# A change to a kernel

A Trainium2 kernel in raw Bass. Each change is traced through the code before it is run; then its result is given, and at the end why.

## The inputs

From the reference program:

~~~python
kernel_name = 'mk_cond_resid_d1_seqx_r2_f48a25'
_drawn_inputs = setup_inputs
def setup_inputs(seed: int=0):
    np.random.seed(seed)
    _w = jnp.asarray
    def _rec_inputs():
        import jax
        import jax.numpy as jnp
        _rk = jax.random.key(seed)
        x = -7.109e-05 + 0.9999 * jax.random.normal(jax.random.fold_in(_rk, 1), (128, 128, 512), jnp.float32)
        _lenS = 128 - jax.random.randint(jax.random.fold_in(_rk, 7), (128,), 0, max(1, 128 // 4) + 1, jnp.int32)
        _lenS2 = 128 - jax.random.randint(jax.random.fold_in(_rk, 8), (128,), 0, max(1, 128 // 4) + 1, jnp.int32)
        itok_B_0_8 = jax.random.randint(jax.random.fold_in(_rk, 11), (128,), 0, 9, jnp.int32)
        return (x, itok_B_0_8)
    x, itok_B_0_8 = _rec_inputs()
    def _L0_cond_setup():
        import jax, jax.numpy as jnp
        import numpy as np
        LN_EPS = 1e-05
        key = jax.random.key(seed)
        ks = jax.random.split(key, 8)
        B, S, H, A, L = (32, 1024, 512, 128, 10)
        return {'hidden_states': jax.random.normal(ks[0], (B, S, H), dtype=jnp.float32), 'language_ids': jax.random.randint(ks[1], (B,), 0, L, dtype=jnp.int64), 'W1': jax.random.normal(ks[2], (L, H, A), dtype=jnp.float32) * (1.0 / np.sqrt(H)), 'b1': jnp.zeros((L, A), dtype=jnp.float32), 'W2': jax.random.normal(ks[3], (L, A, H), dtype=jnp.float32) * (1.0 / np.sqrt(A)), 'b2': jnp.zeros((L, H), dtype=jnp.float32), 'gamma': jnp.ones((L, H), dtype=jnp.float32), 'beta': jnp.zeros((L, H), dtype=jnp.float32)}
    _L0_cond_all = _L0_cond_setup()
    _L0_cond_in = {k: v for k, v in _L0_cond_all.items() if k in ('W1', 'b1', 'W2', 'b2', 'gamma', 'beta')}
    del _L0_cond_all
    return {'x': x, 'itok_B_0_8': itok_B_0_8, 'L0_cond_W1': _L0_cond_in['W1'], 'L0_cond_b1': _L0_cond_in['b1'], 'L0_cond_W2': _L0_cond_in['W2'], 'L0_cond_b2': _L0_cond_in['b2'], 'L0_cond_gamma': _L0_cond_in['gamma'], 'L0_cond_beta': _L0_cond_in['beta']}
def setup_inputs(seed=0):
    import zlib
    import numpy as np
    out = dict(_drawn_inputs(seed))
    spreads = {'L0_cond_b1': (0.0, 0.1),
     'L0_cond_b2': (0.0, 0.1),
     'L0_cond_gamma': (1.0, 0.2),
     'L0_cond_beta': (0.0, 0.1)}
    factors = {}
    for name, (base, spread) in spreads.items():
        noise = np.random.default_rng([zlib.crc32(name.encode()), seed]).standard_normal(out[name].shape)
        drawn = base * np.exp(spread * noise) if base else spread * noise
        out[name] = jnp.asarray(drawn.astype(out[name].dtype))
    for name, factor in factors.items():
        out[name] = (out[name] * factor).astype(out[name].dtype)
    return out
~~~

## The kernel

This version passes the check below.

~~~python
from contextlib import ExitStack
import concourse.bass as bass
from concourse import mybir
F32 = mybir.dt.float32
F32R = mybir.dt.float32r
BF16 = mybir.dt.bfloat16
I32 = mybir.dt.int32
ALU = mybir.AluOpType
ACT = mybir.ActivationFunctionType
LN_EPS = 1e-5
UNROLL = 16
PAIRS = UNROLL // 2
Y_BANKS = 4
LAG = 4
START_LAG = 7
H_SLOTS = 16
H_T_SLOTS = 4
B2_BY_POOL = (1, 5, 9, 13)
B2_LATE = 2
W2_SLOTS = 3
NORM_LAG = 4
def build(nc, x, ids, w1, b1, w2, b2, gamma, beta, out):
    B, S, H = x.shape
    L, _, A = w1.shape
    C = H // 128
    TURNS = B // UNROLL
    W_CHUNKS = 5
    LC = L // W_CHUNKS
    X_AFTER_W2 = (1, 3)
    HIGH_BY_DVE, HIGH_BY_POOL, HIGH_BY_ACT = (0, 2, 3, 4), (1,), ()
    assert S == 128 and A == 128 and H == 512 and B % UNROLL == 0 and TURNS > 2
    x_pairs = x.rearrange("(n b) s h -> s n b h", b=2)
    out_pairs = out.rearrange("(n b) s h -> s n b h", b=2)
    with ExitStack() as ctx:
        def sb(name, shape, dt):
            return ctx.enter_context(nc.sbuf_tensor(name, shape, dt))
        def psum(name, shape, dt):
            return ctx.enter_context(nc.psum_tensor(name, shape, dt))
        def sem(name):
            return ctx.enter_context(nc.semaphore(name))
        w1_all = sb("w1_all", [128, L, C, A], F32)
        w2_stage = sb("w2_stage", [128, W2_SLOTS, LC, H], F32)
        w2_high = sb("w2_high", [128, L, H], F32R)
        w2_low = sb("w2_low", [128, L, H], F32R)
        gamma_all = sb("gamma_all", [128, L, H], F32)
        b2_all = sb("b2_all", [128, L, H], F32)
        x_b2 = sb("x_b2", [128, 2, H], F32)
        beta_all = sb("beta_all", [128, L, H], F32)
        b1_all = sb("b1_all", [128, L], F32)
        rows = sb("rows", [3 * L, H], F32)
        cut = sb("cut", [128, 3, H], BF16)
        parts = sb("parts", [128, H], BF16)
        pick_row = sb("pick_row", [128, 3 * L], BF16)
        pick = sb("pick", [128, 3 * L, 128], BF16)
        identity = sb("identity", [128, 128], F32)
        ids_raw = sb("ids_raw", [1, B], I32)
        ids_fix = sb("ids_fix", [1, 2, B], F32)
        lang_ids = sb("lang_ids", [1, B], I32)
        eps = sb("eps", [128, 1], F32)
        x_io = sb("x_io", [128, UNROLL, H], F32)
        x_T = sb("x_T", [128, 2, C, S], F32)
        h_rows = sb("h_rows", [128, 2, A], F32)
        h_T = sb("h_T", [128, H_T_SLOTS, S], F32)
        h_high = sb("h_high", [128, H_SLOTS, S], F32R)
        h_low = sb("h_low", [128, H_SLOTS, S], F32R)
        squares = cut
        row_sum = sb("row_sum", [128, UNROLL], F32)
        mean = sb("mean", [128, UNROLL], F32)
        sq_sum = sb("sq_sum", [128, UNROLL], F32)
        table_load = sb("table_load", [128, 1], F32)
        std = sb("std", [128, UNROLL], F32)
        rstd = sb("rstd", [128, UNROLL], F32)
        ps_T = [psum(f"ps_T{i}", [128, C, S], F32) for i in range(2)]
        ps_h = psum("ps_h", [128, H], F32)
        ps_hT = psum("ps_hT", [128, H], F32)
        ps_y = [psum(f"ps_y{i}", [128, H], F32) for i in range(Y_BANKS)]
        s_ids = sem("s_ids")
        s_b1 = sem("s_b1")
        s_rows = sem("s_rows")
        s_b2 = sem("s_b2")
        x_b2_ready = sem("x_b2_ready")
        s_w1 = sem("s_w1")
        s_w2 = [sem(f"s_w2_{n}") for n in range(W_CHUNKS)]
        w2_high_ready = [sem(f"w2_high_ready{n}") for n in range(W_CHUNKS)]
        w2_low_ready = sem("w2_low_ready")
        x_loaded = [sem(f"x_loaded{i}") for i in range(PAIRS)]
        ids_step = sem("ids_step")
        ids_ready = sem("ids_ready")
        set_ready = sem("set_ready")
        parts_zero = sem("parts_zero")
        identity_ready = sem("identity_ready")
        pick_step = sem("pick_step")
        pick_ready = sem("pick_ready")
        cut_step = sem("cut_step")
        parts_ready = sem("parts_ready")
        spread = sem("spread")
        spread_act = sem("spread_act")
        spread_dve = sem("spread_dve")
        x_beta_ready = sem("x_beta_ready")
        x_turned = sem("x_turned")
        x_T_ready = sem("x_T_ready")
        h_summed = sem("h_summed")
        h_rows_ready = sem("h_rows_ready")
        h_turned = sem("h_turned")
        h_high_ready = sem("h_high_ready")
        h_T_ready = sem("h_T_ready")
        h_low_ready = sem("h_low_ready")
        adapted = sem("adapted")
        y_ready = sem("y_ready")
        squared = sem("squared")
        scaled = sem("scaled")
        out_ready = sem("out_ready")
        mean_ready = sem("mean_ready")
        std_ready = sem("std_ready")
        rstd_ready = sem("rstd_ready")
        stored = [sem(f"stored{i}") for i in range(PAIRS)]
        block = ctx.enter_context(nc.Block())
        def langs_of(engine, t, n):
            return nc.values_load_multi_w_load_instructions(
                lang_ids[0:1, bass.ds(t, n)], engines=[engine.engine], min_val=0, max_val=L - 1,
                skip_runtime_bounds_check_because="VectorE keeps lang_ids within the tables")[1]
        def seconds_done(j, first, last):
            if j < 0:
                return 0 if first else j - LAG + 1
            if first:
                return max(0, min(j - LAG, (j - START_LAG) * 3 // 2) + 1)
            if last:
                return min(j, j - LAG + 1 + (j + 1) // (UNROLL // (LAG - 1)))
            return j - LAG + 1
        def seconds(j, first, last):
            return range(seconds_done(j - 1, first, last), seconds_done(j, first, last))
        LEFT = B - seconds_done(UNROLL - 1, False, True) - (TURNS - 1) * UNROLL
        LEFT_NORMS = B - seconds_done(UNROLL - 2, False, True) - (TURNS - 1) * UNROLL
        def h_bank(bank, j, early):
            if early and j % 2 == 1:
                bank = ps_y[2 if bank is ps_h else 3]
            return bank[:, 0:128]
        def spread_to(n):
            return (gamma_all if n < L else beta_all)[:, n % L, :]
        def b2_by_pool(j, first):
            return j in B2_BY_POOL[B2_LATE if first else 0:]
        def b2_slot(j):
            return B2_BY_POOL.index(j) % 2
        def b2_count(i, j):
            return i * len(B2_BY_POOL) + B2_BY_POOL.index(j) + 1 - B2_LATE
        def w2_chunk(table, n):
            return table[:, n * LC:(n + 1) * LC, :]
        def of_lang(table, lang):
            return table[:, bass.ds(lang, 1), :].rearrange("p o h -> p (o h)")
        def all_turns(engine, turn):
            turn(0, True, False)
            with engine.Fori(1, TURNS - 1) as i:
                turn(i, False, False)
            turn(TURNS - 1, False, True)
        @block.sync
        def _(sp):
            sp.dma_start(ids_raw[:, :], ids.rearrange("(a b) -> a b", a=1)).then_inc(s_ids, 16)
            for k, table in enumerate((b2, gamma, beta)):
                sp.dma_start(rows[k * L:(k + 1) * L, :], table).then_inc(s_rows, 16)
            def first_x(k):
                sp.dma_start(x_io[:, 2 * k:2 * k + 2, :], x_pairs[:, k, :, :]).then_inc(x_loaded[k], 16)
            def load_w2(n):
                if n >= W2_SLOTS:
                    sp.wait_ge(w2_low_ready, n - W2_SLOTS + 1)
                sp.dma_start(w2_stage[:, n % W2_SLOTS, :, :], w2[n * LC:(n + 1) * LC].rearrange("l a h -> a l h"))\
                    .then_inc(s_w2[n], 16)
            first_x(0)
            for n in range(W_CHUNKS):
                langs = slice(n * LC, (n + 1) * LC)
                sp.dma_start(w1_all[:, langs, :, :], w1[langs].rearrange("l (c p) a -> p l c a", p=128)).then_inc(s_w1, 16)
                if n == 1:
                    sp.wait_ge(parts_zero, 1)
                    for k in range(3):
                        sp.wait_ge(cut_step, 2 * k + 1)
                        sp.dma_start(parts[32 * k:32 * k + 3 * L, :], cut[0:3 * L, k, :]).then_inc(parts_ready, 16)
            first_x(1)
            for n in range(W_CHUNKS):
                load_w2(n)
                if n in X_AFTER_W2:
                    first_x(2 + X_AFTER_W2.index(n))
            for k in range(2 + len(X_AFTER_W2), PAIRS):
                first_x(k)
            sp.dma_start(b2_all[:, :, :], b2.partition_broadcast(128)).then_inc(s_b2, 16)
            def store_pair(i, k):
                sp.wait_ge(out_ready, i * UNROLL + 2 * k + 2)
                sp.dma_start(out_pairs[:, bass.ds(i * PAIRS + k, 1), :, :].rearrange("s o b h -> s (o b) h"),
                             x_io[:, 2 * k:2 * k + 2, :]).then_inc(stored[k], 16)
            def load_pair(i, k):
                sp.wait_ge(stored[k], 16 * i)
                sp.dma_start(x_io[:, 2 * k:2 * k + 2, :],
                             x_pairs[:, bass.ds(i * PAIRS + k, 1), :, :].rearrange("s o b h -> s (o b) h"))\
                    .then_inc(x_loaded[k], 16)
            def turn(i, first, last):
                for k in range(PAIRS):
                    if last and k == PAIRS - 1:
                        for b in range(2):
                            sp.wait_ge(out_ready, B - 1 + b)
                            sp.dma_start(out[B - 2 + b], x_io[:, UNROLL - 2 + b, :]).then_inc(stored[k], 16)
                        continue
                    store_pair(i, k)
                    if k == 0 and not first:
                        load_pair(i, PAIRS - 1)
                    elif k > 0 and not last:
                        load_pair(i + 1, k - 1)
            all_turns(sp, turn)
            for k in range(PAIRS):
                sp.wait_ge(stored[k], 16 * (TURNS + (k == PAIRS - 1)))
        @block.gpsimd
        def _(pool):
            nc.gpsimd.memset(parts[:, :], 0.0).then_inc(parts_zero, 1)
            nc.gpsimd.memset(identity[:, :], 0.0).then_inc(set_ready, 1)
            nc.gpsimd.memset(pick_row[:, :], 0.0).then_inc(set_ready, 1)
            nc.gpsimd.memset(eps[:, :], LN_EPS).then_inc(set_ready, 1)
            pool.wait_ge(set_ready, 3)
            for g in range(3):
                nc.gpsimd.affine_select(out=pick_row[:, :], in_=pick_row[:, :], compare_op=ALU.not_equal, fill=1.0,
                                        base=-32 * g, pattern=[[-1, 3 * L]], channel_multiplier=1).then_inc(pick_step, 1)
                pool.wait_ge(pick_step, g + 1)
            nc.gpsimd.affine_select(out=identity[:, :], in_=identity[:, :], compare_op=ALU.not_equal, fill=1.0,
                                    base=0, pattern=[[-1, 128]], channel_multiplier=1).then_inc(identity_ready, 1)
            def low_h(t, j):
                pool.wait_ge(h_high_ready, t + 1)
                pool.wait_ge(h_T_ready, t + 1)
                nc.gpsimd.tensor_tensor(h_low[:, j % H_SLOTS, :], h_T[:, j % H_T_SLOTS, :],
                                        h_high[:, j % H_SLOTS, :].bitcast(F32), ALU.subtract).then_inc(h_low_ready, 1)
            pool.wait_ge(ids_ready, 1)
            for n in HIGH_BY_POOL:
                pool.wait_ge(s_w2[n], 16)
                nc.gpsimd.tensor_copy(w2_chunk(w2_high, n), w2_stage[:, n % W2_SLOTS, :, :]).then_inc(w2_high_ready[n], 1)
            pool.wait_ge(spread_act, L)
            pool.wait_ge(spread_dve, L)
            def add_beta(t, j, lang):
                pool.wait_ge(y_ready, t + 1)
                nc.gpsimd.tensor_tensor(x_io[:, j, :], x_io[:, j, :], of_lang(beta_all, lang), ALU.add)\
                    .then_inc(x_beta_ready, 1)
            def add_b2(t, j, lang, fresh):
                if not fresh:
                    pool.wait_ge(y_ready, t - 7)
                nc.gpsimd.tensor_tensor(x_b2[:, b2_slot(j), :], x_io[:, j, :], of_lang(b2_all, lang), ALU.add)\
                    .then_inc(x_b2_ready, 1)
            def turn(i, first, last):
                behind = 0 if first else LAG + 1
                langs = langs_of(pool, i * UNROLL - behind, UNROLL - 1 + behind)
                for j in range(UNROLL):
                    t = i * UNROLL + j
                    if not (first and j == 0):
                        low_h(t - 1, (j - 1) % UNROLL)
                    if b2_by_pool(j - 1, first):
                        if first:
                            pool.wait_ge(s_b2, 16)
                        add_b2(t - 1, j - 1, langs[j - 1 + behind], first)
                    for u in seconds(j - 1, first, last):
                        add_beta(i * UNROLL + u, u % UNROLL, langs[u + behind])
            all_turns(pool, turn)
            low_h(B - 1, UNROLL - 1)
            langs = langs_of(pool, B - LEFT_NORMS, LEFT_NORMS)
            for k in range(LEFT_NORMS, 0, -1):
                add_beta(B - k, UNROLL - k, langs[LEFT_NORMS - k])
        @block.scalar
        def _(act):
            act.dma_start(b1_all[:, :], b1.rearrange("l a -> a l"), allow_slow_non_contiguous=True).then_inc(s_b1, 16)
            act.wait_ge(set_ready, 3)
            nc.scalar.activation(table_load[:, :], eps[:, :], ACT.Sqrt, bias=eps[:, 0:1])
            act.wait_ge(pick_step, 3)
            for k in (1, 2, 0):
                nc.scalar.copy(pick[:, k * L:(k + 1) * L, :],
                               pick_row[:, k * L:(k + 1) * L].unsqueeze(2).broadcast_to([128, L, 128])).then_inc(pick_ready, 1)
            act.wait_ge(ids_ready, 1)
            first_langs = langs_of(act, 0, UNROLL - 1)
            for n in range(0, 2 * L, 2):
                act.wait_ge(spread, n + 1)
                nc.scalar.copy(spread_to(n), ps_y[n % Y_BANKS][:, :]).then_inc(spread_act, 1)
            def copy_x_T(t, j, fresh):
                act.wait_ge(x_turned, t + 1)
                if not fresh:
                    act.wait_ge(h_summed, t - 1)
                nc.scalar.copy(x_T[:, j % 2, :, :], ps_T[j % 2][:, :, :]).then_inc(x_T_ready, 1)
            def copy_h(t, j, early):
                act.wait_ge(h_summed, t + 1)
                nc.scalar.copy(h_rows[:, j % 2, :], h_bank(ps_h, j, early)).then_inc(h_rows_ready, 1)
            def relu(t, j, lang, fresh, early):
                act.wait_ge(h_turned, t + 1)
                if not fresh:
                    act.wait_ge(adapted, t - H_SLOTS + 1)
                if not (fresh and j < H_T_SLOTS):
                    act.wait_ge(h_low_ready, t - H_T_SLOTS + 1)
                bias = b1_all[:, bass.ds(lang, 1)]
                nc.scalar.activation(h_high[:, j % H_SLOTS, :], h_bank(ps_hT, j, early), ACT.Relu, bias=bias).then_inc(h_high_ready, 1)
                nc.scalar.activation(h_T[:, j % H_T_SLOTS, :], h_bank(ps_hT, j, early), ACT.Relu, bias=bias).then_inc(h_T_ready, 1)
            def square(t, j):
                act.wait_ge(y_ready, t + 1)
                nc.scalar.activation(squares[:, j % 2, :], ps_y[j % Y_BANKS][:, :], ACT.Square, scale=-float(H),
                                     bias=row_sum[:, j:j + 1], accum_out=sq_sum[:, j:j + 1]).then_inc(squared, 1)
            def root(t, j):
                act.wait_ge(squared, t + 1)
                nc.scalar.activation(std[:, j - 1:j + 1], sq_sum[:, j - 1:j + 1], ACT.Sqrt, scale=float(H) ** -3,
                                     bias=eps[:, 0:1]).then_inc(std_ready, 1)
            def turn(i, first, last):
                behind = 0 if first else 1
                langs = first_langs if first else langs_of(act, i * UNROLL - behind, UNROLL - 1 + behind)
                for j in range(UNROLL):
                    t = i * UNROLL + j
                    early = first and j < START_LAG
                    if not early:
                        relu(t - 1, (j - 1) % UNROLL, langs[j - 1 + behind], first, first and j - 1 < START_LAG)
                    if not (last and j == UNROLL - 1):
                        copy_x_T(t + 1, (j + 1) % UNROLL, first and j < 1)
                    copy_h(t, j, early)
                    if early and j > 0:
                        relu(t - 1, j - 1, langs[j - 1], True, True)
                    if first and j + 1 in HIGH_BY_ACT:
                        high_w2(j + 1)
                    for u in seconds(j - 1, first, last):
                        norm_sums(i * UNROLL + u, u % UNROLL)
            def high_w2(n):
                act.wait_ge(s_w2[n], 16)
                nc.scalar.copy(w2_chunk(w2_high, n), w2_stage[:, n % W2_SLOTS, :, :]).then_inc(w2_high_ready[n], 1)
            def norm_sums(t, j):
                square(t, j)
                if j % 2 == 1:
                    root(t, j)
            act.wait_ge(s_b1, 16)
            copy_x_T(0, 0, True)
            all_turns(act, turn)
            relu(B - 1, UNROLL - 1, langs_of(act, B - 1, 1)[0], False, False)
            for k in range(LEFT_NORMS, 0, -1):
                norm_sums(B - k, UNROLL - k)
        @block.tensor
        def _(pe):
            def turn_x(t, i, j):
                if j % 2 == 0:
                    pe.wait_ge(x_loaded[j // 2], 16 * (i + 1))
                for c in range(C):
                    last = nc.tensor.transpose(ps_T[j % 2][:, c, :], x_io[:, j, c * 128:(c + 1) * 128], identity[:, :])
                last.then_inc(x_turned, 1)
            def first_product(t, j, lang, early):
                pe.wait_ge(x_T_ready, t + 1)
                for c in range(C):
                    last = nc.tensor.matmul(h_bank(ps_h, j, early), x_T[:, j % 2, c, :],
                                            w1_all[:, bass.ds(lang, 1), c, :].rearrange("p o a -> p (o a)"),
                                            start=(c == 0), stop=(c == C - 1))
                last.then_inc(h_summed, 1)
            def turn_h(t, j, early):
                pe.wait_ge(h_rows_ready, t + 1)
                nc.tensor.transpose(h_bank(ps_hT, j, early), h_rows[:, j % 2, :], identity[:, :]).then_inc(h_turned, 1)
            def second_product(t, j, lang, fresh, early):
                h = j % H_SLOTS
                if not fresh:
                    pe.wait_ge(out_ready, t - Y_BANKS + 1)
                bank = ps_y[j % Y_BANKS][:, :]
                with_b2 = not b2_by_pool(j, early)
                if with_b2:
                    nc.tensor.matmul(bank, of_lang(pick, lang), parts[:, :], start=True, stop=False)
                pe.wait_ge(h_high_ready, t + 1)
                nc.tensor.matmul(bank, h_high[:, h, :], of_lang(w2_high, lang), start=not with_b2, stop=False)
                nc.tensor.matmul(bank, h_high[:, h, :], of_lang(w2_low, lang), start=False, stop=False)
                pe.wait_ge(h_low_ready, t + 1)
                nc.tensor.matmul(bank, h_low[:, h, :], of_lang(w2_high, lang), start=False, stop=True)\
                    .then_inc(adapted, 1)
            def turn(i, first, last):
                behind = 0 if first else LAG
                langs = first_langs if first else langs_of(pe, i * UNROLL - behind, UNROLL + behind)
                for j in range(UNROLL):
                    t = i * UNROLL + j
                    early = first and j < START_LAG
                    if not early:
                        turn_h(t - 1, (j - 1) % UNROLL, first and j - 1 < START_LAG)
                    if not (last and j == UNROLL - 1):
                        turn_x(t + 1, i + (j + 1) // UNROLL, (j + 1) % UNROLL)
                    first_product(t, j, langs[j + behind], early)
                    if early and j > 0:
                        turn_h(t - 1, j - 1, True)
                    if first and j == START_LAG:
                        for n in range(W_CHUNKS):
                            pe.wait_ge(w2_high_ready[n], 1)
                        pe.wait_ge(w2_low_ready, W_CHUNKS)
                    for u in seconds(j, first, last):
                        second_product(i * UNROLL + u, u % UNROLL, langs[u + behind], first and u < Y_BANKS, first)
            pe.wait_ge(identity_ready, 1)
            turn_x(0, 0, 0)
            pe.wait_ge(ids_ready, 1)
            first_langs = langs_of(pe, 0, UNROLL)
            pe.wait_ge(parts_ready, 48)
            pe.wait_ge(pick_ready, 1)
            for n in range(2 * L):
                if n == L:
                    pe.wait_ge(pick_ready, 2)
                if n >= Y_BANKS:
                    pe.wait_ge(spread_dve if n % 2 else spread_act, (n - Y_BANKS) // 2 + 1)
                nc.tensor.matmul(ps_y[n % Y_BANKS][:, :], pick[:, L + n, :], parts[:, :], start=True, stop=True)\
                    .then_inc(spread, 1)
            pe.wait_ge(s_w1, 16 * W_CHUNKS)
            pe.wait_ge(spread_act, L)
            pe.wait_ge(spread_dve, L)
            pe.wait_ge(pick_ready, 3)
            all_turns(pe, turn)
            turn_h(B - 1, UNROLL - 1, False)
            langs = langs_of(pe, B - LEFT, LEFT)
            for k in range(LEFT, 0, -1):
                second_product(B - k, UNROLL - k, langs[LEFT - k], False, False)
        @block.vector
        def _(dve):
            dve.wait_ge(s_ids, 16)
            nc.vector.tensor_scalar(ids_fix[:, 0, :], ids_raw[:, :], 0.0, float(L), ALU.is_lt, ALU.mult).then_inc(ids_step, 1)
            dve.wait_ge(ids_step, 1)
            nc.vector.tensor_tensor(ids_fix[:, 1, :], ids_raw[:, :], ids_fix[:, 0, :], ALU.add).then_inc(ids_step, 1)
            dve.wait_ge(ids_step, 2)
            nc.vector.tensor_scalar(lang_ids[:, :], ids_fix[:, 1, :], 0.0, float(L - 1), ALU.max, ALU.min).then_inc(ids_ready, 1)
            dve.wait_ge(s_rows, 3 * 16)
            nc.vector.tensor_copy(cut[0:3 * L, 0, :], rows[:, :]).then_inc(cut_step, 1)
            dve.wait_ge(cut_step, 1)
            nc.vector.tensor_tensor(rows[:, :], rows[:, :], cut[0:3 * L, 0, :], ALU.subtract).then_inc(cut_step, 1)
            dve.wait_ge(cut_step, 2)
            nc.vector.tensor_copy(cut[0:3 * L, 1, :], rows[:, :]).then_inc(cut_step, 1)
            dve.wait_ge(cut_step, 3)
            nc.vector.tensor_tensor(rows[:, :], rows[:, :], cut[0:3 * L, 1, :], ALU.subtract).then_inc(cut_step, 1)
            dve.wait_ge(cut_step, 4)
            nc.vector.tensor_copy(cut[0:3 * L, 2, :], rows[:, :]).then_inc(cut_step, 1)
            for n in range(1, 2 * L, 2):
                dve.wait_ge(spread, n + 1)
                nc.vector.tensor_copy(spread_to(n), ps_y[n % Y_BANKS][:, :]).then_inc(spread_dve, 1)
            dve.wait_ge(spread_act, L)
            dve.wait_ge(spread_dve, L)
            for n in range(W_CHUNKS):
                if n in HIGH_BY_DVE:
                    dve.wait_ge(s_w2[n], 16)
                    nc.vector.tensor_copy(w2_chunk(w2_high, n), w2_stage[:, n % W2_SLOTS, :, :]).then_inc(w2_high_ready[n], 1)
                dve.wait_ge(w2_high_ready[n], 1)
                nc.vector.tensor_tensor(w2_chunk(w2_low, n), w2_stage[:, n % W2_SLOTS, :, :], w2_chunk(w2_high, n).bitcast(F32),
                                        ALU.subtract).then_inc(w2_low_ready, 1)
            dve.wait_ge(ids_ready, 1)
            def add_x(t, i, j, early):
                dve.wait_ge(adapted, t + 1)
                x_rows = x_io[:, j, :]
                if b2_by_pool(j, early):
                    dve.wait_ge(x_b2_ready, b2_count(i, j))
                    x_rows = x_b2[:, b2_slot(j), :]
                bank = ps_y[j % Y_BANKS][:, :]
                nc.vector.scalar_tensor_tensor(bank, bank, 1.0, x_rows, ALU.mult, ALU.add,
                                               accum_out=row_sum[:, j:j + 1]).then_inc(y_ready, 1)
            def means(t, j):
                dve.wait_ge(y_ready, t + 1)
                nc.vector.tensor_scalar(mean[:, j - 1:j + 1], row_sum[:, j - 1:j + 1], 1.0 / H, None, ALU.mult)\
                    .then_inc(mean_ready, 1)
            def invert(q, j):
                dve.wait_ge(std_ready, q + 1)
                nc.vector.reciprocal(rstd[:, j:j + 2], std[:, j:j + 2]).then_inc(rstd_ready, 1)
            def scale(t, q, j, lang):
                if j % 2 == 0:
                    dve.wait_ge(mean_ready, q + 1)
                    dve.wait_ge(squared, t + 2)
                bank = ps_y[j % Y_BANKS][:, :]
                nc.vector.scalar_tensor_tensor(bank, bank, mean[:, j:j + 1], of_lang(gamma_all, lang),
                                               ALU.subtract, ALU.mult).then_inc(scaled, 1)
            def finish(t, q, j):
                if j % 2 == 0:
                    dve.wait_ge(rstd_ready, q + 1)
                dve.wait_ge(scaled, t + 1)
                dve.wait_ge(x_beta_ready, t + 1)
                nc.vector.scalar_tensor_tensor(x_io[:, j, :], ps_y[j % Y_BANKS][:, :], rstd[:, j:j + 1],
                                               x_io[:, j, :], ALU.mult, ALU.add).then_inc(out_ready, 1)
            def step(i, j, langs, has_norm, has_means, has_sum, early=False):
                t = i * UNROLL + j
                late = (j - NORM_LAG) % UNROLL
                q = (i + (j - NORM_LAG) // UNROLL) * PAIRS + late // 2
                if has_norm:
                    if late % 2 == 0:
                        invert(q, late)
                        for b in range(2):
                            scale(t - NORM_LAG, q, late + b, langs[b])
                    finish(t - NORM_LAG, q, late)
                if has_means and j % 2 == 1:
                    means(t - 2, (j - 2) % UNROLL)
                if has_sum:
                    add_x(t - 1, i + (j - 1) // UNROLL, (j - 1) % UNROLL, early)
            def turn(i, first, last):
                behind = 0 if first else NORM_LAG
                langs = langs_of(dve, i * UNROLL - behind, UNROLL - NORM_LAG + behind)
                for j in range(UNROLL):
                    has_norm = not (first and j < NORM_LAG)
                    step(i, j, langs[j - NORM_LAG + behind:] if has_norm else None, has_norm,
                         not (first and j < 2), not (first and j == 0), first)
            all_turns(dve, turn)
            langs = langs_of(dve, B - NORM_LAG, NORM_LAG)
            for j in range(NORM_LAG):
                step(TURNS, j, langs[j:], True, j == 1, j == 0)
INPUTS = ["x", "itok_B_0_8", "L0_cond_W1", "L0_cond_b1", "L0_cond_W2", "L0_cond_b2", "L0_cond_gamma", "L0_cond_beta"]
def kernel(**inputs):
    import numpy as np
    import concourse.bacc as bacc
    from concourse.bass_utils import run_bass_kernel_spmd
    nc = bacc.Bacc("TRN2", target_bir_lowering=False, num_devices=1)
    arrays, args = {}, []
    for name in INPUTS:
        a = np.ascontiguousarray(inputs[name])
        arrays[f"in_{name}"] = a
        args.append(nc.dram_tensor(f"in_{name}", a.shape, mybir.dt.from_np(a.dtype), kind="ExternalInput").ap())
    out = nc.dram_tensor("out", inputs["x"].shape, F32, kind="ExternalOutput").ap()
    build(nc, *args, out)
    return run_bass_kernel_spmd(nc, [arrays], core_ids=[0]).results[0]["out"]
~~~

## The check

Each version is built for the chip and then run in the instruction-level simulator with its race detector on. The run must end, and the outputs must be finite and agree with the reference within bounds. A version can fail by a data race, a semaphore race, a deadlock, NaN or inf, wrong values, a read of memory that it has not written, or a refusal by the build. The simulator fills memory that was never written with NaN and refuses most reads of bytes that still belong to an earlier tile.

## Change 1, to the kernel above

~~~diff
--- before.py
+++ after.py
@@ -123,7 +123,7 @@
             if j < 0:
                 return 0 if first else j - LAG + 1
             if first:
-                return max(0, min(j - LAG, (j - START_LAG) * 3 // 2) + 1)
+                return max(0, min(j - LAG, (j - START_LAG) * 6 // 5) + 1)
             if last:
                 return min(j, j - LAG + 1 + (j + 1) // (UNROLL // (LAG - 1)))
             return j - LAG + 1
~~~

### Trace

1. One hunk. In `seconds_done`, the `first` branch's slope goes from `3 // 2` to `6 // 5`. It alters the ranges from `seconds(...)` in turn 0. On PE these drive `second_product` (banks `ps_y`, semaphore `adapted`), on ACT `norm_sums` (`squared`, `std_ready`), and on Pool `add_beta` (`x_beta_ready`). DVE's `step` does not use `seconds`.

2. Tabulate `max(0, min(j - 4, (j - 7) * k) + 1)` for turn 0. The old slope gives, for j=7..15: 1, 2, 4, 5, 7, 8, 10, 11, 12. The new slope gives, with (j-7)*6//5 = 0, 1, 2, 3, 4, 6, 7, 8, 9: 1, 2, 3, 4, 5, 7, 8, 9, 10. At j=6, -6//5 = -2, so the count is 0 in both. No range runs backwards, and no product starts before j=7.

3. Does the turn 0 to turn 1 boundary still join? In turn 1, j=0, PE uses `range(seconds_done(-1, False, False), seconds_done(0, False, False))` = range(-4, -3), so u=-4 and t=16-4=12. The old turn 0 ended at count 12, having done t=0..11, and joins exactly. The new one ends at 10, having done t=0..9. Products t=10 and t=11 are issued nowhere.

4. ACT and Pool use `seconds(j - 1, ...)`. Turn 0 ends at `seconds_done(14)`: old 11, new 9. Turn 1, j=0, takes `seconds(-1)` = range(-5, -4), so t=11. Items t=9 and t=10 are missing from `norm_sums` and `add_beta`.

5. Do early h banks still clear before products overwrite them? `h_bank` uses `ps_y[2]` and `ps_y[3]` for odd j below 7. New products 2 and 3 come at j=9 and j=10, no earlier than before. At j=9, `turn_h(8)` has waited for `h_rows_ready` >= 9, which places the copies of h(1), h(3) and h(5) before it. For `ps_y[3]`, product 3 waits `h_high_ready` >= 4, while the last early reader is `relu(5)`'s second activation, counted by `h_T_ready`. Product 3 also follows `turn_h(9)`, whose wait on copy_h(9) stands after relu(8) in the ACT stream, and ScalarE is strict FIFO; product 3 is only later than in the old schedule. No new overlap arises here.

6. Does turn 0 itself run through? `second_product(9)` at j=15 is not fresh and waits `out_ready` >= 6. DVE step 9 runs `finish(5)` (sixth increment) before `add_x(8)`. It needs `scale(4)` with `squared` >= 6, covered by square(5), and `x_beta_ready` >= 6, covered by Pool's add_beta(5). So product 9 is issued and `adapted` reaches 10.
ACT reaches square(8) and Pool reaches add_beta(8) at j=15. Both need `y_ready` >= 9, which needs `adapted` >= 9. That is met.

7. DVE step 10: late=6 gives `invert`, then `scale(6)` waiting `squared` >= 8, supplied by square(7). `finish(6)` makes `out_ready` 7. `add_x(9)` waits `adapted` >= 10, met, and `x_b2_ready` >= `b2_count(0, 9)` = 0+2+1-2 = 1, supplied by `add_b2(9)` at Pool j=10 without a y_ready wait.

8. DVE step 11: `finish(7)` waits `x_beta_ready` >= 8, available, and makes `out_ready` 8. `means(9)` waits `y_ready` >= 10, met. `add_x(10)` waits `adapted` >= 11.

9. Who supplies the eleventh `adapted`? Only the next `second_product`, which is t=12 in turn 1, j=0. It is not fresh and begins with `pe.wait_ge(out_ready, t - Y_BANKS + 1)` = 9. The ninth `out_ready` is `finish(8)` in DVE step 12, behind step 11's blocked `add_x(10)` on the same engine. PE waits for DVE and DVE waits for PE.

10. Can anything else break the cycle? `adapted` is incremented only in `second_product`, and `out_ready` only in `finish`. Before product 12, PE runs `turn_h(15)`, `turn_x(17)` and `first_product(16)`; none touches either. ACT then stops at square(11), needing `y_ready` >= 12 while it stands at 10. Pool stops at add_beta(11) for the same reason. SP waits for `out_ready` >= 10 to store pair 4, while the count is 8.

11. Could wrong data show first? Reading bank 2 for the missing t=10 would need `add_x(10)` to pass its wait, which it never does. Products 0..9 use the same operands as before. `LEFT` and `LEFT_NORMS` depend on the `last` branch and lie beyond the stop.

12. The fault met first is the cycle of step 9, certain on every schedule because both waits are fixed counts. Wrong values from skipped items would need execution past it. The forecast is a deadlock with `adapted` at 10 and `out_ready` at 8.

Verdict before the run: it deadlocks (chance of passing: 1 in 100).

### Result

The version deadlocked.

~~~text
DeadlockException: Deadlock detected!
simulate(): machine quiescent with 10 timeline(s) still parked — deadlock:
  Core 0: DVE waits for PE, PE waits for DVE.
  The program has branches, so an instruction said to be still to come may never run.
  Core 0: DVE is stuck at I-4958 (TensorScalarPtr, kernel.py:439): adapted (Sem146) is 10 and must be >= 11. PE I-2987 (Matmult, kernel.py:358) would add 1, but comes 7 instructions after I-5946, where PE is stuck; 35 more instructions would add to it.
  Core 0: PE is stuck at I-5946 (FusedRegOps, just before kernel.py:353): out_ready (Sem150) is 8 and must be >= 9. DVE I-4980 (TensorScalarPtr, kernel.py:460) would add 1, but comes 8 instructions after I-4958, where DVE is stuck; 39 more instructions would add to it.
  Core 0: ACT is stuck at I-1411 (Activation, kernel.py:292): y_ready (Sem147) is 10 and must be >= 12. DVE I-4958 (TensorScalarPtr, kernel.py:439) would add 1, but DVE is stuck at it; 37 more instructions would add to it.
  Core 0: SP is stuck at I-99 (DMACopy, kernel.py:186): out_ready (Sem150) is 8 and must be >= 10. DVE I-4980 (TensorScalarPtr, kernel.py:460) would add 1, bu
~~~

## Trying a fix

Steps 3, 8 and 9 found this: `adapted` is 10, wants 11; `out_ready` is 8, wants 9. The `6 // 5` ramp must still end at 11 for j=14 and 12 for j=15. Mending `seconds_done` restores the skipped items on PE, ACT and Pool together.

~~~diff
--- before.py
+++ after.py
@@ -124,5 +124,5 @@
                 return 0 if first else j - LAG + 1
             if first:
-                return max(0, min(j - LAG, (j - START_LAG) * 6 // 5) + 1)
+                return max(0, min(j - LAG, (j - START_LAG) * 6 // 5 + max(0, j + LAG - UNROLL)) + 1)
             if last:
                 return min(j, j - LAG + 1 + (j + 1) // (UNROLL // (LAG - 1)))
~~~

For j=7..15 the counts become 1, 2, 3, 4, 5, 7, 9, 11, 12, so PE joins at 12 and ACT and Pool at 11. The risk is two products in one step: product 8 at j=13 needs square(5), and product 10 at j=14 needs square(7). ACT issues those at j=13 and j=14, after first products that PE issues earlier. Bank waits stay as they were, so a pass is likely. Chance of passing: 95 in 100.

The patched version passed the check.

The run confirms that turn 0 now joins turn 1 and that no deadlock or race follows in the simulator; it was not run on a chip. The patch cures the fault: every skipped item is issued. It gives up the `6 // 5` slope from j=13 on, and by j=14 the count equals that of `3 // 2`; counts stay lower at j=9 to 13. `all_turns` could instead issue the missing items between turns, but on three engines.

## Why change 1 failed

The rule comes from the code: turn 0 must end at the count where the steady turns begin, for PE at j=15 and for ACT and Pool one step behind. Before the change the cap `j - LAG` secured this: `(j - START_LAG) * 3 // 2` had caught up with it by j=14, so the ramp ended on the steady formula `j - LAG + 1`.

On a chip (not run) the same semaphore waits could never be met; the Trainium skill names an unsatisfiable set of waits as a usual cause of kernel hangs.

The trace in hindsight. Steps 3, 8 and 9 decided it, and they hold. The message also bears out step 10 for ACT and SP. Its printed part does not reach Pool, so Pool's stop at `add_beta(11)` rests on the code. The ACT and Pool gap of step 4 is a second effect of the same seam; the patched version does not have it.

To carry over. When the ramp of a software pipeline changes, compute its last count and the first index of the steady turn for every engine that uses it, including those one step behind; a gap leaves in-order consumers waiting for items nobody issues.
